# A change to a kernel

A Trainium2 kernel in raw Bass. Each change is traced through the code before it is run; then its result is given, and at the end why.

## The inputs

From the reference program:

~~~python
kernel_name = 'mk_sandwich_d1_jaxref_r4_9863d5'
~~~

The reference program's inputs, by name, type and shape:

~~~text
L0_attn_hidden_states: float32 [2, 2048, 1024]
L0_attn_w_qkv: float32 [1536, 1024]
L0_attn_b_qkv: float32 [1536]
L0_attn_w_dense: float32 [1024, 1024]
L0_attn_b_dense: float32 [1024]
L0_ffn_W_base: float32 [1024, 1024]
L0_ffn_b_base: float32 [1024]
L0_ffn_W_router: float32 [8, 1024]
L0_ffn_A: float32 [8, 16, 1024]
L0_ffn_B: float32 [8, 1024, 16]
~~~

## The kernel

This version passes the check below. Parts that the changes do not touch are left out, as marked.

~~~python
from contextlib import ExitStack
import numpy as np
import concourse.bass as bass
from concourse import mybir
F32 = mybir.dt.float32
F32R = mybir.dt.float32r
BF16 = mybir.dt.bfloat16
ALU = mybir.AluOpType
ACT = mybir.ActivationFunctionType
AX = mybir.AxisListType
P = 128
BATCH, SEQ, HID = 2, 2048, 1024
HEADS, GROUPS = 32, 8
HD = HID // HEADS
QPG = HEADS // GROUPS
EXPERTS, RANK = 8, 16
ER = EXPERTS * RANK
KC = HID // P
TG = 512
NTG = BATCH * SEQ // TG
TPG = TG // P
UPB = SEQ // TG
QK_TILES = GROUPS + GROUPS * HD // P
BLOCK, LOCAL, VERT = 64, 16, 8
BPT = P // BLOCK
LT = LOCAL // BPT
EPS = 1e-5
SM_SCALE = 1.0 / HD
NEG = -1.0e30
CREDIT = 16
def max_segments(tile):
    end = (tile + 1) * P
    if tile < LT:
        start, pieces = 0, []
        while end - start > 0:
            width = (end - start) % 512 or 512
            pieces.append((start, width))
            start += width
        return pieces
    start = (tile - LT) * P + BLOCK
    return [(start, BLOCK)] + [(start + BLOCK + i * 512, 512) for i in range(2)]
def has_vertical(tile):
    return tile > (VERT - 1) // BPT + LT
def edge_is_vertical(tile):
    return (BPT * (tile - LT) + 2) % VERT == 0
def steps_of(unit):
    first = unit * TPG
    last = first + TPG - 1
    steps = []
    for key in range(0, last + 1):
        lo = max(key, first)
        full = min(key + LT - 1, last)
        start = (lo - first) * P
        mid = max(full - first + 1, 0) * P if full >= lo else start
        end = mid
        if first <= key + LT <= last:
            end = mid + (P if edge_is_vertical(key + LT) else BLOCK)
        if (BPT * key + 2) % VERT == 0 and has_vertical(last) and key + LT < last:
            end = TG
        if end > start:
            steps.append((key, start, mid, end))
# ... lines 62 to 67 stand in the diff
        ps = lambda name: ctx.enter_context(nc.psum_tensor(name, [P, 512], F32))
        sem = lambda name: ctx.enter_context(nc.semaphore(name))
        wqk = sb("wqk", [P, KC, QK_TILES * P])
        wv = sb("wv", [P, KC, GROUPS * HD])
        bqk = sb("bqk", [P, QK_TILES])
        bv = sb("bv", [P, GROUPS * HD])
        idn = sb("idn_p", [P, P])
        xin = sb("xin", [P, TPG, HID])
        stats = sb("stats_p", [P, TPG, 2, 6])
        mean_var = sb("mean_var_p", [P, TPG, 2])
        var_eps = sb("var_eps_p", [P, TPG])
        minus_half = sb("minus_half_p", [P, TPG])
        rstd = sb("rstd_p", [P, TPG])
        xn = [sb(f"xn{i}", [P, HID]) for i in range(2)]
        x_t = [sb(f"x_t{i}", [P, KC, TG]) for i in range(2)]
        cos_sin = [sb(f"cos_sin{i}", [P, 2, TG]) for i in range(2)]
        raw = [sb(f"raw{i}", [P, TG]) for i in range(2)]
        swapped = [sb(f"swapped{i}", [P, TG]) for i in range(2)]
        with_cos = [sb(f"with_cos{i}", [P, TG]) for i in range(2)]
        with_sin = [sb(f"with_sin{i}", [P, TG]) for i in range(2)]
        turned = [sb(f"turned{i}", [P, TG]) for i in range(2)]
        hi = [sb(f"hi{i}", [P, TG], F32R) for i in range(2)]
        lo = [sb(f"lo{i}", [P, TG], F32R) for i in range(2)]
        v_sb = [sb(f"v_sb{i}", [P, GROUPS * HD]) for i in range(2)]
        ps_t = [ps(f"ps_t{i}") for i in range(2)]
        ps_qk = [ps(f"ps_qk{i}") for i in range(4)]
        ps_v = [ps(f"ps_v{i}") for i in range(2)]
        passed = sem("passed_p")
        weights_in = sem("weights_in")
        consts_in = sem("consts_in")
        wv_in = sem("wv_in")
        x_in = [sem(f"x_in{t}") for t in range(TPG)]
        rope_in = [sem(f"rope_in{i}") for i in range(2)]
        stats_done = sem("stats_done")
        aggr_done = sem("aggr_done")
        eps_done = sem("eps_done")
        rstd_done = sem("rstd_done")
        xn_done = sem("xn_done")
        tr_done = sem("tr_done")
        xt_done = sem("xt_done")
        qk_done = sem("qk_done")
        raw_done = sem("raw_done")
        swap_done = sem("swap_done")
        cos_done = sem("cos_done")
        sin_done = sem("sin_done")
        turned_done = sem("turned_done")
        hi_done = sem("hi_done")
        lo_done = sem("lo_done")
        vps_done = sem("vps_done")
        v_done = sem("v_done")
        qk_stored = [sem(f"qk_stored{i}") for i in range(2)]
        v_stored = [sem(f"v_stored{i}") for i in range(2)]
        def x_tile(n, t):
# ... lines 121 to 134 left out
        def _(sp):
# ... lines 136 to 138 left out
            sp.dma_start(idn[:], ident).then_inc(consts_in, 16)
# ... lines 140 to 150 left out
            def body(n, j, last):
                if not last:
                    sp.dma_start(cos_sin[1 - j][:], rope[bass.ds(n + 1, 1)].rearrange("o p a s -> (o p) a s")
                                 ).then_inc(rope_in[1 - j], 16)
                for r in range(QK_TILES):
# ... lines 156 to 164 left out
                    if r in MOVE_AT and not last and not (isinstance(n, int) and n + 2 > LAST):
                        t = MOVE_AT.index(r)
# ... lines 167 to 177 left out
        def _(pool):
# ... lines 179 to 186 left out
            def body(n, j, last):
                pool.wait_ge(rope_in[j], table_loads(n, j))
                if not last:
# ... lines 190 to 198 left out
        def _(act):
            act.sem_inc(raw_done, CREDIT)
            act.sem_inc(xt_done, CREDIT)
            def move(n, t, buf):
                for half in range(2):
                    act.wait_ge(tr_done, (n * TPG + t) * 2 + half + 1)
                    act.activation(x_t[buf][:, half * 4:half * 4 + 4, t * P:(t + 1) * P],
                                   ps_t[half][:].rearrange("p (k s) -> p k s", k=4),
                                   ACT.Copy).then_inc(xt_done, 1)
# ... lines 208 to 210 left out
            def body(n, j, last):
                def split_hi(r):
# ... lines 213 to 215 left out
                    act.activation(hi[r % 2][:], turned[r % 2][:], ACT.Copy,
                                   scale=SM_SCALE if r < GROUPS else 1.0).then_inc(hi_done, 1)
                for r in range(QK_TILES + 2):
# ... lines 219 to 226 left out
                    if r in MOVE_AT and not last:
                        move(n + 1, MOVE_AT.index(r), 1 - j)
            loop_groups(act, body)
        @block.vector
        def _(dve):
# ... lines 232 to 235 left out
            def group_stats(n):
                for t in range(TPG):
                    dve.wait_ge(x_in[t], (n + 1) * 16)
                    for half in range(2):
                        last = dve.bn_stats(stats[:, t, half, :], xin[:, t, half * 512:(half + 1) * 512])
                    last.then_inc(stats_done, 1)
                for t in range(TPG):
                    dve.wait_ge(stats_done, n * TPG + t + 1)
                    dve.sem_inc(passed, 1)
                    last = dve.bn_aggr(mean_var[:, t, :], stats[:, t].rearrange("p a b -> p (a b)"))
                last.then_inc(aggr_done, 1)
# ... lines 247 to 259 left out
            def body(n, j, last):
                dve.wait_ge(rope_in[j], table_loads(n, j))
                if not last:
                    group_stats(n + 1)
                for r in range(QK_TILES + 3):
# ... lines 265 to 274 left out
                    if r >= 3:
                        q = r - 3
                        dve.wait_ge(hi_done, n * QK_TILES + q + 1)
                        dve.scalar_tensor_tensor(lo[q % 2][:], turned[q % 2][:],
# ... lines 279 to 281 left out
                    if 1 <= r <= QK_TILES:
# ... lines 283 to 286 left out
                        dve.tensor_tensor(turned[(r - 1) % 2][:], with_cos[(r - 1) % 2][:],
                                          with_sin[(r - 1) % 2][:], ALU.add).then_inc(turned_done, 1)
                    if r in NORM_AT and not last:
                        normalise(n + 1, NORM_AT.index(r))
# ... lines 291 to 297 left out
        def _(pe):
            def transposes(n, t):
                pe.wait_ge(xn_done, n * TPG + t + 1)
                for half in range(2):
                    pe.wait_ge(xt_done, (n * TPG + t - 1) * 2 + half + 1 + CREDIT)
                    for c in range(4):
                        k = half * 4 + c
                        last = pe.transpose(ps_t[half][:, c * P:(c + 1) * P],
                                            xn[t % 2][:, k * P:(k + 1) * P], idn[:])
                    last.then_inc(tr_done, 1)
# ... lines 308 to 312 left out
            def body(n, j, last):
                pe.wait_ge(xt_done, (n + 1) * TPG * 2 + CREDIT)
                for r in range(QK_TILES):
# ... lines 316 to 321 left out
                    if r in MOVE_AT and not last:
                        transposes(n + 1, MOVE_AT.index(r))
# ... lines 324 to 330 left out
def attend(nc, masks, ident, q_hi, q_lo, k_hi, k_lo, v_in, o_out, sum_out, finish_weights):
    STEPS = [steps_of(u) for u in range(UPB)]
    NS = [len(s) for s in STEPS]
    CHUNKS = [[(tl, h, c) for h in range(QPG) for tl in range(TPG)
               for c in range(len(max_segments(u * TPG + tl)))] for u in range(UPB)]
    NCH = [len(c) for c in CHUNKS]
    UNITS = 2 * UPB
    step0 = [sum(NS[w % UPB] for w in range(u)) for u in range(UNITS + 1)]
    chunk0 = [sum(NCH[w % UPB] for w in range(u)) for u in range(UNITS + 1)]
    fixes = [[s for s in STEPS[u] if s[0] >= u * TPG or s[3] > s[2]] for u in range(UPB)]
    fix0 = [sum(len(fixes[w % UPB]) * QPG for w in range(u)) for u in range(UNITS + 1)]
    BODY_STEPS, BODY_CHUNKS, BODY_FIXES = step0[-1], chunk0[-1], fix0[-1]
    assert BODY_STEPS % 2 == 0 and all(n % 2 == 0 for n in NCH)
    BODIES = BATCH * GROUPS // 2
    with ExitStack() as ctx:
        sb = lambda name, shape, dt=F32: ctx.enter_context(nc.sbuf_tensor(name, shape, dt))
        ps = lambda name: ctx.enter_context(nc.psum_tensor(name, [P, 512], F32))
        sem = lambda name: ctx.enter_context(nc.semaphore(name))
        kp = [sb(f"kp{i}", [P, SEQ], F32R) for i in range(2)]
        qp = [sb(f"qp{i}", [P, QPG, TG], F32R) for i in range(4)]
        v1 = [sb(f"v1_{i}", [P, SEQ // P, 2 * HD]) for i in range(2)]
        probs = [[sb(f"probs{i}_{h}", [P, TG]) for h in range(QPG)] for i in range(2)]
        part_max = sb("part_max", [P, QPG * TPG, 3])
        neg_max = [sb(f"neg_max{i}", [P, QPG * TPG]) for i in range(2)]
        max_row = [sb(f"max_row{i}", [QPG * TPG, P], F32R) for i in range(2)]
        o_sb = [sb(f"o_sb{i}", [P, 2, TG]) for i in range(2)]
        idn = sb("idn_a", [P, P])
        idn_bf = sb("idn_bf", [P, P], BF16)
        mask_f = sb("mask_f", [P, P + BLOCK])
        mask_bf = sb("mask_bf", [P, P + BLOCK], BF16)
        ps_max = [ps(f"ps_max{i}") for i in range(2)]
        ps_s = [ps(f"ps_s{h}") for h in range(QPG)]
        ps_o = [ps(f"ps_o{i}") for i in range(2)]
        passed = sem("passed_a")
        consts_in = sem("consts_in_a")
        consts_bf = sem("consts_bf")
        ones_set = sem("ones_set")
        q_in = [sem(f"q_in{i}") for i in range(4)]
        k_in = [sem(f"k_in{i}") for i in range(2)]
        v_in_s = [sem(f"v_in{i}") for i in range(2)]
        row_in = [sem(f"row_in{i}") for i in range(2)]
        chunk_done = sem("chunk_done")
        reduced = sem("reduced")
        neg_done = sem("neg_done")
        rowt_done = sem("rowt_done")
        row_done = sem("row_done")
        scores_done = sem("scores_done")
        exp_done = sem("exp_done")
        fix_done = sem("fix_done")
        pv_done = sem("pv_done")
        o_done = sem("o_done")
        o_stored = [sem(f"o_stored{i}") for i in range(2)]
        weights3_in = sem("weights3_in")
        block = ctx.enter_context(nc.Block())
        def body_groups(n):
            b = n >> 2
            if not isinstance(n, int):
                b.max_val = BATCH - 1
            return b, (n & 3) * 2
        def load_q(sp, n, u):
            b, g = body_groups(n)
            blk = (b * UPB + u % UPB) * GROUPS + g + u // UPB
            for part, src in ((0, q_hi), (1, q_hi), (2, q_lo)):
                sp.dma_start(qp[u % 4][part * HD:(part + 1) * HD].bitcast(F32),
                             src[bass.ds(blk, 1)].rearrange("o (h d) s -> (o d) h s", h=QPG).bitcast(F32)
                             ).then_inc(q_in[u % 4], 16)
        def load_kv(sp, n, j):
            b, g = body_groups(n)
            for part, src in ((0, k_hi), (1, k_lo), (2, k_hi)):
                sp.dma_start(kp[j][part * HD:(part + 1) * HD].rearrange("d (n s) -> d n s", n=UPB).bitcast(F32),
                             src.rearrange("(n g) d s -> n g d s", g=GROUPS)[bass.ds(b * UPB, UPB), bass.ds(g + j, 1)]
                             .rearrange("n o d s -> (o d) n s").bitcast(F32)
                             ).then_inc(k_in[j], 16)
# ... lines 404 to 436 stand in the diff
            body(BODIES - 1, True)
        @block.sync
        def _(sp):
            for i in range(2):
                sp.sem_inc(row_in[i], CREDIT)
                sp.sem_inc(o_stored[i], CREDIT)
            sp.dma_start(idn[:], ident).then_inc(consts_in, 16)
            sp.dma_start(mask_f[:], masks).then_inc(consts_in, 16)
            def put_row(u, n):
                sp.wait_ge(row_done, n * UNITS + u + 1 + CREDIT)
                sp.dma_start(qp[u % 4][3 * HD:3 * HD + 1].bitcast(F32), max_row[u % 2][:].bitcast(F32)
                             ).then_inc(row_in[u % 2], 16)
            def store_o(n, u):
                sp.wait_ge(o_done, (n * UNITS + u + 1) * 2 + CREDIT)
                b, g = body_groups(n)
                blk = (b * UPB + u % UPB) * GROUPS + g + u // UPB
                for hh in range(2):
                    for dst, first, size in ((o_out, 0, HD), (sum_out, HD, 1)):
                        sp.dma_start(dst[bass.ds(blk, 1)].rearrange("o (i h d) s -> h (o d) i s", i=2, h=2)[hh],
                                     o_sb[u % 2][hh * 2 * HD + first:hh * 2 * HD + first + size]
                                     ).then_inc(o_stored[u % 2], 16)
            load_kv(sp, 0, 0)
# ... lines 459 to 479 stand in the diff
            loop_bodies(sp, body)
            for i in range(2):
                sp.wait_ge(o_stored[i], CREDIT + BODIES * UNITS // 2 * 64)
        @block.gpsimd
        def _(pool):
            for j in range(2):
                pool.memset(v1[j][:, :, HD:2 * HD], 1.0).then_inc(ones_set, 1)
            def body(n, last):
                for u in range(UNITS):
                    for s, (key, start, mid, end) in enumerate(STEPS[u % UPB]):
                        step = step0[u] + s
                        if (key, start, mid, end) not in fixes[u % UPB]:
                            continue
                        for h in range(QPG):
                            pool.wait_ge(exp_done, (n * BODY_STEPS + step) * QPG + h + 1)
                            pool.sem_inc(passed, 1)
                            p = probs[step % 2][h]
                            if key >= (u % UPB) * TPG:
                                pool.affine_select(out=p[:, start:start + P], in_=p[:, start:start + P],
                                                   compare_op=ALU.is_ge, fill=0.0, base=0,
                                                   pattern=[[1, P]], channel_multiplier=-1
                                                   ).then_inc(fix_done, 1)
                            else:
                                pool.affine_select(out=p[:, mid:end], in_=p[:, mid:end],
                                                   compare_op=ALU.is_ge, fill=0.0, base=-BLOCK,
                                                   pattern=[[0, end - mid]], channel_multiplier=1
                                                   ).then_inc(fix_done, 1)
            loop_bodies(pool, body)
        @block.scalar
        def _(act):
            act.sem_inc(row_done, CREDIT)
# ... lines 511 to 543 stand in the diff
        def _(dve):
            dve.sem_inc(reduced, CREDIT)
            dve.sem_inc(neg_done, CREDIT)
            dve.wait_ge(consts_in, 32)
            dve.tensor_copy(idn_bf[:], idn[:]).then_inc(consts_bf, 1)
# ... lines 549 to 584 stand in the diff
                start, width = segs[seg]
                k = kp[(u // UPB) % 2]
                bank = ps_max[c % 2]
                if c == 0:
                    pe.wait_ge(q_in[u % 4], n * 96 + (u // 4 + 1) * 48)
                    if u % UPB == 0:
                        pe.wait_ge(k_in[(u // UPB) % 2], n * 48 + (u // UNITS + 1) * 48)
                if row_unit is not None:
                    pe.wait_ge(row_done, n * UNITS + row_unit + 1 + CREDIT)
                pe.wait_ge(reduced, n * BODY_CHUNKS + first_chunk(u) + c - 1 + CREDIT)
                diag = seg == len(segs) - 1
                edge = tile >= LT and seg == 0 and not edge_is_vertical(tile)
                lhs = qp[u % 4][0:3 * HD, h, tl * P:(tl + 1) * P]
                if seg == 0 and has_vertical(tile):
                    vert = (VERT - 1) * BLOCK
                    step = start - vert
                    rhs = k[0:3 * HD, vert:vert + 2 * step].rearrange("p (a b) -> p a b", a=2)[:, :, 0:BLOCK]
                    mm = pe.matmul(bank[:, 0:2 * BLOCK], lhs, rhs, start=True, stop=not edge)
                    at = BLOCK
                else:
                    mm = pe.matmul(bank[:, 0:width], lhs, k[0:3 * HD, start:start + width],
                                   start=True, stop=not (edge or diag))
                    at = 0
                if edge:
                    mm = pe.matmul(bank[:, at:at + BLOCK], idn_bf[:], mask_bf[:, P:P + BLOCK],
                                   start=False, stop=True)
                if diag:
# ... lines 612 to 621 stand in the diff
                j, step = (u // UPB) % 2, u // UNITS * BODY_STEPS + step0[u % UNITS] + s
                if s == 0:
                    pe.wait_ge(row_in[u % 2], (n * (UNITS // 2) + u // 2 + 1) * 16 + CREDIT)
                if step > 0:
                    pe.wait_ge(exp_done, (n * BODY_STEPS + step - 1) * QPG + h + 1)
                pe.matmul(ps_s[h][:, start:end], kp[j][0:3 * HD + 1, key * P:(key + 1) * P],
                          qp[u % 4][0:3 * HD + 1, h, start:end], start=True, stop=True
                          ).then_inc(scores_done, 1)
            def context(u, s, h, n):
                key, start, mid, end = STEPS[u % UPB][s]
                if (key, start, mid, end) in fixes[u % UPB]:
                    before = len([x for x in STEPS[u % UPB][:s] if x in fixes[u % UPB]])
                    pe.wait_ge(fix_done, n * BODY_FIXES + fix0[u] + before * QPG + h + 1)
                pe.wait_ge(exp_done, (n * BODY_STEPS + step0[u] + s) * QPG + h + 1)
                if s == 0:
                    if u % UPB == 0:
                        pe.wait_ge(v_in_s[u // UPB], n * 16 + 16)
                    pe.wait_ge(o_done, (n * UNITS + u - 1) * 2 + h // 2 + 1 + CREDIT)
                rows = slice((h % 2) * 2 * HD, (h % 2 + 1) * 2 * HD)
                mm = pe.matmul(ps_o[h // 2][rows, start:end], v1[(u // UPB) % 2][:, key, :],
# ... lines 642 to 691 stand in the diff
    with ExitStack() as ctx:
        sb = lambda name, shape, dt=F32: ctx.enter_context(nc.sbuf_tensor(name, shape, dt))
        ps = lambda name, width=512: ctx.enter_context(nc.psum_tensor(name, [P, width], F32))
        sem = lambda name: ctx.enter_context(nc.semaphore(name))
        two = lambda name, shape: [sb(f"{name}{i}", shape) for i in range(2)]
        idn = sb("idn_f", [P, P])
        bd, bb = sb("bd", [P, HID]), sb("bb", [P, HID])
        rev = sb("rev", [P, EXPERTS])
        minus_half = sb("minus_half_f", [P, 1])
        ctx_t, inv, xt = two("ctx_t", [P, KC, P]), two("inv", [P, KC, P]), two("x_res", [P, HID])
        a_sb, y_sb, x1 = two("a_sb", [P, HID]), two("y_sb", [P, HID]), two("x1_", [P, HID])
        xn2, x2_t = two("xn2_", [P, HID]), two("x2_t", [P, KC, P])
        f_sb, z_sb, out_sb = two("f_sb", [P, HID]), two("z_sb", [P, HID]), two("out_sb", [P, HID])
        stats = [two(f"stats{k}_", [P, 2, 6]) for k in range(3)]
        mean_var = [two(f"mean_var{k}_", [P, 2]) for k in range(3)]
        var_eps = [two(f"var_eps{k}_", [P, 1]) for k in range(3)]
        rstd = [two(f"rstd{k}_", [P, 1]) for k in range(3)]
        shift = [two(f"shift{k}_", [P, 1]) for k in range(3)]
        logits, top, first, second = (two(f"{k}_", [P, EXPERTS]) for k in ("logits", "top", "first", "second"))
        score, best = two("score", [P, EXPERTS]), two("best", [P, 1])
        gap, expo, half, w1, w2 = (two(f"{k}_", [P, 1]) for k in ("gap", "expo", "half", "w1", "w2"))
        comb, hw, hw_t = two("comb", [P, EXPERTS]), two("hw", [P, ER]), two("hw_t", [P, P])
        ps_d, ps_f = ps("ps_d", HID), ps("ps_f", HID)
        ps_x = [ps(f"ps_x{i}") for i in range(2)]
        ps_ra, ps_h = ps("ps_ra"), ps("ps_h")
        passed = sem("passed_f")
        consts_in = sem("consts_in_f")
        sums_in = sem("sums_in")
        sums_inv = sem("sums_inv")
        inv_kept = sem("inv_kept")
        half_set = sem("half_set")
        o_loaded = [sem(f"o_loaded{i}") for i in range(2)]
        inv_loaded = [sem(f"inv_loaded{i}") for i in range(2)]
        x_loaded = [sem(f"x_loaded{i}") for i in range(2)]
        out_stored = [sem(f"out_stored{i}") for i in range(2)]
        ctx_done = sem("ctx_done")
        dense_done = sem("dense_done")
        a_done = sem("a_done")
        eps_done = [sem(f"eps_done{k}") for k in range(3)]
        rstd_done = [sem(f"rstd_done{k}") for k in range(3)]
        shift_done = [sem(f"shift_done{k}") for k in range(3)]
        y_done = sem("y_done")
        x1_done = sem("x1_done")
        xn2_done = sem("xn2_done")
        x2_turned = sem("x2_turned")
        x2_moved = sem("x2_moved")
        ra_done = sem("ra_done")
        gap_done = sem("gap_done")
        expo_done = sem("expo_done")
        hw_done = sem("hw_done")
        hwt_turned = sem("hwt_turned")
        hwt_done = sem("hwt_done")
        ffn_done = sem("ffn_done")
# ... lines 745 to 758 left out
        def _(sp):
# ... lines 760 to 762 left out
            sp.dma_start(idn[:], ident).then_inc(consts_in, 16)
# ... lines 764 to 770 left out
            def load(n, t):
# ... lines 772 to 776 left out
                for h in range(QPG):
# ... lines 778 to 795 left out
        def _(pool):
# ... lines 797 to 818 left out
        def _(act):
            act.sem_inc(x2_moved, CREDIT)
            act.sem_inc(hwt_done, CREDIT)
            def affine(k, src, dst, n, t, done):
                n, i = n + t // TPG, t % 2
                act.wait_ge(shift_done[k], n * TPG + t % TPG + 1)
                act.activation(dst[i][:], src[i][:], ACT.Identity, bias=shift[k][i][:],
                               scale=rstd[k][i][:]).then_inc(done, 1)
            affine(0, a_sb, y_sb, 0, 0, y_done)
            def body(n, t, rest):
                i = t % 2
                for half_ in range(2):
                    act.wait_ge(x2_turned, (n * TPG + t) * 2 + half_ + 1)
                    act.activation(x2_t[i][:, half_ * 4:half_ * 4 + 4, :],
                                   ps_x[half_][:].rearrange("p (k s) -> p k s", k=4), ACT.Copy
# ... lines 834 to 837 left out
                act.activation(hw_t[i][:], ps_h[:, 0:P], ACT.Copy).then_inc(hwt_done, 1)
# ... lines 839 to 844 left out
        def _(dve):
# ... lines 846 to 848 left out
            count = [0]
            def link(ins, n):
                ins.then_inc(chain if n is not None else chain_first, 1)
                count[0] += 1
                if n is None:
                    dve.wait_ge(chain_first, count[0])
                else:
                    dve.wait_ge(chain, n * LINKS_PER_BODY + count[0])
# ... lines 857 to 892 left out
            def router(n, t):
# ... lines 894 to 898 left out
                def one_hot(dst, values, value):
                    link(dve.scalar_tensor_tensor(score[i][:], values, value, rev[:],
                                                  op0=ALU.is_equal, op1=ALU.mult), n)
                    link(dve.reduce_max(best[i][:], score[i][:], AX.X), n)
                    link(dve.tensor_scalar(dst[i][:], score[i][:], best[i][:], None, ALU.is_equal), n)
                one_hot(first, logits[i][:], top[i][:, 0:1])
                link(dve.scalar_tensor_tensor(logits[i][:], first[i][:], -3.0e38, logits[i][:],
# ... lines 906 to 910 left out
                link(dve.tensor_scalar(half[i][:], expo[i][:], 1.0, 0.5, ALU.add, ALU.mult), n)
                link(dve.reciprocal(w1[i][:], half[i][:]), n)
                link(dve.tensor_tensor(w2[i][:], w1[i][:], expo[i][:], ALU.mult), n)
                link(dve.tensor_scalar(comb[i][:], first[i][:], w1[i][:], None, ALU.mult), n)
# ... lines 915 to 937 left out
            def body(n, t, rest):
                if t == 0:
                    count[0] = 0
# ... lines 941 to 948 left out
                assert t < TPG - 1 or rest == 0 or count[0] == LINKS_PER_BODY, count
            loop_tiles(dve, body)
        @block.tensor
        def _(pe):
# ... lines 953 to 965 left out
            def body(n, t, rest):
# ... lines 967 to 970 left out
                for half_ in range(2):
                    pe.wait_ge(x2_moved, (tile - 1) * 2 + half_ + 1 + CREDIT)
                    for c in range(4):
                        k = half_ * 4 + c
                        mm = pe.transpose(ps_x[half_][:, c * P:(c + 1) * P],
                                          xn2[i][:, k * P:(k + 1) * P], idn[:])
# ... lines 977 to 989 left out
                pe.transpose(ps_h[:, 0:P], hw[i][:], idn[:]).then_inc(hwt_turned, 1)
# ... lines 991 to 996 left out
def build(nc, x, w_qk, b_qk, w_v, b_v, w_dense, b_dense, w_base, b_base, w_ra, b_lora, rope, ident,
          masks, rev_index, out):
    kept = lambda name, shape, dt: nc.dram_tensor(name, shape, dt, kind="Internal").ap()
    q_hi, q_lo = (kept(f"q_{k}", [NTG * GROUPS, QPG * HD, TG], F32R) for k in ("hi", "lo"))
    k_hi, k_lo = (kept(f"k_{k}", [NTG * GROUPS, HD, TG], F32R) for k in ("hi", "lo"))
    v_all = kept("v_all", [BATCH * SEQ, GROUPS * HD], F32)
    o_all = kept("o_all", [NTG * GROUPS, QPG * HD, TG], F32)
    sums = kept("sums", [NTG * GROUPS, QPG, TG], F32)
    inv_sums = kept("inv_sums", [NTG * GROUPS, QPG, TG], F32)
    k_tiles = [k.rearrange("(a g) d s -> a (g d) s", g=P // HD) for k in (k_hi, k_lo)]
    project(nc, x, w_qk, b_qk, w_v, b_v, rope, ident, q_hi, q_lo, k_tiles[0], k_tiles[1], v_all)
    with ExitStack() as ctx:
        sb = lambda name, shape: ctx.enter_context(nc.sbuf_tensor(name, shape, F32))
# ... lines 1010 to 1014 left out
        loads.append((bl[:], b_lora))
        attend(nc, masks, ident, q_hi, q_lo, k_hi, k_lo, v_all, o_all, sums, loads)
        finish(nc, (wd, wb, wra, bl), x, b_dense, b_base, rev_index, ident, o_all, sums, inv_sums, out)
def rope_table():
    half = np.arange(0, HD, 2, dtype=np.float32) / np.float32(HD)
    inv_freq = (np.float32(1.0) / np.power(np.float32(1000000.0), half)).astype(np.float32)
# ... lines 1021 to 1027 left out
def kernel(L0_attn_hidden_states, L0_attn_w_qkv, L0_attn_b_qkv, L0_attn_w_dense, L0_attn_b_dense,
# ... lines 1029 to 1032 left out
    w = arr(L0_attn_w_qkv).reshape(GROUPS, QPG + 2, HD, HID)
    b = arr(L0_attn_b_qkv).reshape(GROUPS, QPG + 2, HD)
    w_qk = np.concatenate([w[:, :QPG].reshape(-1, HID), w[:, QPG].reshape(-1, HID)]).T
    b_qk = np.concatenate([b[:, :QPG].reshape(-1), b[:, QPG].reshape(-1)]).reshape(QK_TILES, P).T
    lora_a = arr(L0_ffn_A).reshape(ER, HID)
    masks = np.zeros((P, P + BLOCK), np.float32)
    masks[:, :P][np.triu_indices(P, 1)] = NEG
    masks[P // 2:, P:] = NEG
    given = {
# ... lines 1042 to 1044 left out
        "w_v": w[:, QPG + 1].reshape(-1, HID).T,
        "b_v": b[:, QPG + 1].reshape(-1),
# ... lines 1047 to 1057 left out
    given = {k: np.ascontiguousarray(v) for k, v in given.items()}
    nc = bacc.Bacc("TRN2", target_bir_lowering=False, num_devices=1)
    aps = [nc.dram_tensor(f"{k}_dram", v.shape, F32, kind="ExternalInput").ap() for k, v in given.items()]
    out = nc.dram_tensor("out_dram", [BATCH * SEQ, HID], F32, kind="ExternalOutput").ap()
    build(nc, *aps, out)
    result = run_bass_kernel_spmd(nc, [{f"{k}_dram": v for k, v in given.items()}], core_ids=[0])
    return result.results[0]["out_dram"].reshape(BATCH, SEQ, HID)
~~~

## The check

Each version is built for the chip and then run in the instruction-level simulator with its race detector on. The run must end, and the outputs must be finite and agree with the reference within bounds. A version can fail by a data race, a semaphore race, a deadlock, NaN or inf, wrong values, a read of memory that it has not written, or a refusal by the build. The simulator fills memory that was never written with NaN and refuses most reads of bytes that still belong to an earlier tile.

## Change 1, to the kernel above

~~~diff
--- before.py
+++ after.py
@@ -62,6 +62,57 @@
     steps.sort(key=lambda s: (s[0] != first, s[0]))
     assert steps[0][1] == 0 and steps[0][2] == TG
     return steps
+def bank_width(tile, seg):
+    width = max_segments(tile)[seg][1]
+    return width + BLOCK if seg == 0 and has_vertical(tile) else width
+SLOTS = 6
+def interleave(steps, chunks):
+    LEAD, FIXED_STEP, FIXED_CHUNK = 0.38, 250, 60
+    places, now = [], 0
+    for u in range(UPB):
+        for s, (_, start, _, end) in enumerate(steps[u]):
+            span = end - start + FIXED_STEP
+            places += [(now + span * slot / SLOTS, u, s, slot) for slot in range(SLOTS)]
+            now += span
+    cost = [bank_width(u * TPG + tl, seg) + FIXED_CHUNK for u in range(UPB) for tl, _, seg in chunks[u]]
+    order = [(u, c) for u in range(UPB) for c in range(len(chunks[u]))]
+    slots = [[[[] for _ in range(SLOTS)] for _ in steps[u]] for u in range(UPB)]
+    rows = [{} for _ in range(UPB)]
+    first, spent = [], 0
+    waiting = []
+    def place(time):
+        wrap = time < 0
+        time += now if wrap else 0
+        index = next(i for i, p in enumerate(places) if p[0] >= time or i == len(places) - 1)
+        return wrap, places[index][1:]
+    for (u, c), width in zip(order, cost):
+        time = (spent / sum(cost) - LEAD) * now
+        spent += width
+        wrap, (pu, ps, slot) = place(time)
+        slots[pu][ps][slot].append((u + (UPB if wrap else 0), c))
+        if c == len(chunks[u]) - 1:
+            waiting.append((time + now / 60, u))
+        if wrap:
+            first.append(("chunk", u, c))
+    both = [(time - now, u, s, slot, True) for time, u, s, slot in places] + [(*p, False) for p in places]
+    for time, unit in waiting:
+        _, u, s, _, wrap = next(p for p in both if p[0] >= time and p[3] == 0 and p[2] + 1 < len(steps[p[1]]))
+        assert s not in rows[u]
+        rows[u][s] = unit + (UPB if wrap else 0)
+    base = [sum(len(c) for c in chunks[:u]) for u in range(UPB)]
+    base += [base[u] + sum(len(c) for c in chunks) for u in range(UPB)]
+    for u in range(UPB):
+        for s in rows[u]:
+            later = [x for pu in range(u, UPB) for ps in range(s if pu == u else 0, len(steps[pu]))
+                     for sl in slots[pu][ps] for x in sl]
+            later = later or [(x[0] + UPB, x[1]) for x in slots[0][0][0]]
+            unit, c = later[0]
+            rows[u][s] = (rows[u][s], base[unit] + c)
+    turned = sorted((r[0] - UPB, r[1] - base[UPB]) for row in rows for r in row.values() if r[0] >= UPB)
+    for unit, count in reversed(turned):
+        at = [i for i, e in enumerate(first) if e[0] == "chunk" and base[e[1]] + e[2] == count]
+        first.insert(at[0] if at else len(first), ("row", unit, count))
+    return slots, rows, first
 def project(nc, x, w_qk, b_qk, w_v, b_v, rope, ident, q_hi, q_lo, k_hi, k_lo, v_out):
     with ExitStack() as ctx:
         sb = lambda name, shape, dt=F32: ctx.enter_context(nc.sbuf_tensor(name, shape, dt))
@@ -404,33 +455,16 @@
             sp.dma_start(v1[j][:, :, 0:HD],
                          v_in[bass.ds(b * SEQ, SEQ), bass.ds((g + j) * HD, HD)].rearrange("(t p) d -> p t d", p=P)
                          ).then_inc(v_in_s[j], 16)
-        EARLY = 4
-        HEAD = EARLY + 12
-        STREAM = [[(2, EARLY, HEAD)], [(1, HEAD, NCH[2])], [(1, 0, NCH[3])],
-                  [(1, 0, NCH[0]), (2, 0, NCH[1]), (3, 0, EARLY)]]
-        ROWS = [[], [(1, NCH[2] - HEAD)], [(1, NCH[3])],
-                [(1, NCH[0] + EARLY), (2, NCH[0] + NCH[1] + EARLY)]]
-        def plan_of(v):
-            stream = [(ahead, c) for ahead, a, z in STREAM[v] for c in range(a, z)]
-            steps = NS[v] if not ROWS[v] else NS[v] - 2
-            weight = [end - start for _, start, _, end in STEPS[v][:steps]]
-            rows, done, slots = {}, 0, []
-            left = list(ROWS[v])
-            for s in range(NS[v]):
-                if left and s < NS[v] - 1 and done >= left[0][1] and s not in rows:
-                    rows[s] = left.pop(0)[0]
-                upto = len(stream) * sum(weight[:s + 1]) // sum(weight)
-                take = stream[done:upto - upto % 2]
-                done += len(take)
-                slots.append([take[i * len(take) // 4:(i + 1) * len(take) // 4] for i in range(4)])
-            assert done == len(stream) and not left, (v, done, left)
-            return slots, rows
-        PLANS = [plan_of(v) for v in range(UPB)]
-        def bank_width(tile, seg):
-            width = max_segments(tile)[seg][1]
-            return width + BLOCK if seg == 0 and has_vertical(tile) else width
         def first_chunk(u):
             return u // UNITS * BODY_CHUNKS + chunk0[u % UNITS]
+        slots, rows, first = interleave(STEPS, CHUNKS)
+        def chunks_in(u, last):
+            return [(w + u - u % UPB, c) for step in slots[u % UPB] for slot in step for w, c in slot
+                    if not (last and w + u - u % UPB >= UNITS)]
+        def rows_in(u, last):
+            ahead = u // UPB * (BODY_CHUNKS // 2)
+            return {s: (w + u - u % UPB, count + ahead) for s, (w, count) in rows[u % UPB].items()
+                    if not (last and w + u - u % UPB >= UNITS)}
         def loop_bodies(eng, body):
             with eng.Fori(0, BODIES - 1) as n:
                 body(n, False)
@@ -459,21 +493,21 @@
             for u in range(3):
                 load_q(sp, 0, u)
             load_kv(sp, 0, 1)
-            put_row(0, 0)
-            put_row(1, 0)
+            for what, unit, _ in first:
+                if what == "row":
+                    put_row(unit, 0)
             def body(n, last):
                 for u in range(UNITS):
                     if not (last and u + 3 >= UNITS):
                         sp.wait_ge(scores_done, (n * BODY_STEPS + step0[u]) * QPG + CREDIT)
                         load_q(sp, n + (u + 3) // UNITS, (u + 3) % UNITS)
                     if u == UPB and not last:
-                        sp.wait_ge(pv_done, n * BODY_STEPS + step0[UPB] + CREDIT)
+                        sp.wait_ge(pv_done, (n * BODY_STEPS + step0[UPB]) * 2 + CREDIT)
                         load_kv(sp, n + 1, 0)
                     if u > 0:
                         store_o(n, u - 1)
-                    if not (last and u + 1 == UNITS):
-                        for ahead, _ in ROWS[u % UPB]:
-                            put_row(u + ahead, n)
+                    for unit, _ in rows_in(u, last).values():
+                        put_row(unit, n)
                 store_o(n, UNITS - 1)
                 if not last:
                     load_kv(sp, n + 1, 1)
@@ -511,33 +545,37 @@
             act.sem_inc(o_done, CREDIT)
             for dst, src in finish_weights:
                 act.dma_start(dst, src).then_inc(weights3_in, 16)
-            def row(u, n):
+            def row(u, n, bank):
                 act.wait_ge(rowt_done, n * UNITS + u + 1)
                 act.wait_ge(row_in[u % 2], (n * (UNITS // 2) + u // 2) * 16 + CREDIT)
-                act.activation(max_row[u % 2][:], ps_max[0][0:QPG * TPG, 0:P], ACT.Copy
+                act.activation(max_row[u % 2][:], ps_max[bank][0:QPG * TPG, 0:P], ACT.Copy
                                ).then_inc(row_done, 1)
-            def out(u, n):
-                act.wait_ge(pv_done, n * BODY_STEPS + step0[u + 1] + CREDIT)
-                act.wait_ge(o_stored[u % 2], (n * (UNITS // 2) + u // 2) * 64 + CREDIT)
-                for i in range(2):
-                    act.activation(o_sb[u % 2][:, i, :], ps_o[i][:], ACT.Copy).then_inc(o_done, 1)
-            row(0, 0)
-            row(1, 0)
+            def out(u, n, i):
+                act.wait_ge(pv_done, (n * BODY_STEPS + step0[u + 1]) * 2 - 1 + i + CREDIT)
+                if i == 0:
+                    act.wait_ge(o_stored[u % 2], (n * (UNITS // 2) + u // 2) * 64 + CREDIT)
+                act.activation(o_sb[u % 2][:, i, :], ps_o[i][:], ACT.Copy).then_inc(o_done, 1)
+            for what, unit, count in first:
+                if what == "row":
+                    row(unit, 0, count % 2)
             def body(n, last):
                 for u in range(UNITS):
-                    final = last and u + 1 == UNITS
+                    turned = rows_in(u, last)
                     for s, (key, start, mid, end) in enumerate(STEPS[u % UPB]):
                         step = step0[u] + s
-                        act.wait_ge(pv_done, n * BODY_STEPS + step - 1 + CREDIT)
                         for h in range(QPG):
+                            if h % 2 == 0:
+                                act.wait_ge(pv_done, (n * BODY_STEPS + step - 2) * 2 + h // 2 + 1 + CREDIT)
                             act.wait_ge(scores_done, (n * BODY_STEPS + step) * QPG + h + 1 + CREDIT)
                             act.activation(probs[step % 2][h][:, start:end], ps_s[h][:, start:end],
                                            ACT.Exp).then_inc(exp_done, 1)
-                            if h == 0 and s - 1 in PLANS[u % UPB][1] and not final:
-                                row(u + PLANS[u % UPB][1][s - 1], n)
-                        if s == 0 and u > 0:
-                            out(u - 1, n)
-                out(UNITS - 1, n)
+                            if h == 0 and s - 1 in turned:
+                                unit, count = turned[s - 1]
+                                row(unit, n, count % 2)
+                            if s == 0 and u > 0 and h % 2:
+                                out(u - 1, n, h // 2)
+                out(UNITS - 1, n, 0)
+                out(UNITS - 1, n, 1)
             loop_bodies(act, body)
             act.wait_ge(weights3_in, 16 * len(finish_weights))
         @block.vector
@@ -549,36 +587,34 @@
             dve.tensor_copy(mask_bf[:], mask_f[:]).then_inc(consts_bf, 1)
             for j in range(2):
                 dve.memset(kp[j][3 * HD:3 * HD + 1, :].bitcast(F32), 1.0).then_inc(ones_set, 1)
-            def maxima(u, n, a, z):
-                if a == 0:
+            def maxima(u, n, c):
+                if c == 0:
                     dve.wait_ge(neg_done, n * UNITS + u + CREDIT)
                 chunk_n = n * BODY_CHUNKS + first_chunk(u)
-                for c in range(a, z):
-                    tl, h, seg = CHUNKS[u % UPB][c]
-                    width = bank_width((u % UPB) * TPG + tl, seg)
-                    dve.wait_ge(chunk_done, chunk_n + c + 1)
-                    dve.reduce_max(part_max[:, h * TPG + tl, seg:seg + 1], ps_max[c % 2][:, 0:width],
-                                   AX.X).then_inc(reduced, 1)
-                if z == NCH[u % UPB]:
+                tl, h, seg = CHUNKS[u % UPB][c]
+                width = bank_width((u % UPB) * TPG + tl, seg)
+                dve.wait_ge(chunk_done, chunk_n + c + 1)
+                dve.reduce_max(part_max[:, h * TPG + tl, seg:seg + 1], ps_max[c % 2][:, 0:width],
+                               AX.X).then_inc(reduced, 1)
+                if c == NCH[u % UPB] - 1:
                     n_seg = len(max_segments((u % UPB) * TPG))
-                    dve.wait_ge(reduced, chunk_n + z + CREDIT)
+                    dve.wait_ge(reduced, chunk_n + c + 1 + CREDIT)
                     dve.wait_ge(row_done, n * UNITS + u - 1 + CREDIT)
                     dve.tensor_reduce(neg_max[u % 2][:], part_max[:, :, 0:n_seg], AX.X, ALU.max,
                                       negate=True).then_inc(neg_done, 1)
-            maxima(0, 0, 0, NCH[0])
-            maxima(1, 0, 0, NCH[1])
-            maxima(2, 0, 0, EARLY)
+            for what, unit, c in first:
+                if what == "chunk":
+                    maxima(unit, 0, c)
             def body(n, last):
                 for u in range(UNITS):
-                    if not (last and u + 1 == UNITS):
-                        for ahead, a, z in STREAM[u % UPB]:
-                            maxima(u + ahead, n, a, z)
+                    for unit, c in chunks_in(u, last):
+                        maxima(unit, n, c)
             loop_bodies(dve, body)
         @block.tensor
         def _(pe):
             pe.sem_inc(scores_done, CREDIT)
             pe.sem_inc(pv_done, CREDIT)
-            def chunk(u, c, n, row_unit=None):
+            def chunk(u, c, n, row_unit):
                 tl, h, seg = CHUNKS[u % UPB][c]
                 tile = (u % UPB) * TPG + tl
                 segs = max_segments(tile)
@@ -612,10 +648,11 @@
                     mm = pe.matmul(bank[:, width - P:width], idn_bf[:], mask_bf[:, 0:P],
                                    start=False, stop=True)
                 mm.then_inc(chunk_done, 1)
-            def turn_row(u, n, chunks):
+            def turn_row(u, n, count, last):
                 pe.wait_ge(neg_done, n * UNITS + u + 1 + CREDIT)
-                pe.wait_ge(reduced, n * BODY_CHUNKS + chunks - 1 + CREDIT)
-                pe.transpose(ps_max[0][0:QPG * TPG, 0:P], neg_max[u % 2][:], idn[:]
+                pe.wait_ge(reduced, n * BODY_CHUNKS + (min(count, BODY_CHUNKS + 1) if last else count)
+                           - 1 + CREDIT)
+                pe.transpose(ps_max[count % 2][0:QPG * TPG, 0:P], neg_max[u % 2][:], idn[:]
                              ).then_inc(rowt_done, 1)
             def scores(u, s, h, n):
                 key, start, mid, end = STEPS[u % UPB][s]
@@ -642,50 +679,47 @@
                                probs[(step0[u] + s) % 2][h][:, start:end],
                                start=(s == 0), stop=(s == NS[u % UPB] - 1), skip_group_check=True,
                                tile_position=(0, (h % 2) * 2 * HD))
-                if h == QPG - 1:
+                if h % 2:
                     mm.then_inc(pv_done, 1)
             pe.wait_ge(consts_bf, 2)
             pe.wait_ge(ones_set, 4)
-            for c in range(NCH[0]):
-                chunk(0, c, 0)
-            for c in range(NCH[1]):
-                if c == EARLY:
-                    turn_row(0, 0, first_chunk(1) + c)
-                chunk(1, c, 0, 0 if c == EARLY else None)
-            for c in range(EARLY):
-                chunk(2, c, 0)
-            turn_row(1, 0, first_chunk(2) + EARLY)
+            row_unit = None
+            for what, unit, c in first:
+                if what == "row":
+                    turn_row(unit, 0, c, False)
+                    row_unit = unit
+                else:
+                    chunk(unit, c, 0, row_unit)
+                    row_unit = None
             for h in range(QPG):
                 scores(0, 0, h, 0)
+            row_before = row_unit
             def body(n, last):
-                row_unit = 1
+                row_unit = row_before
                 for u in range(UNITS):
-                    final = last and u + 1 == UNITS
-                    slots, rows = PLANS[u % UPB]
+                    turned = rows_in(u, last)
                     for s in range(NS[u % UPB]):
-                        for slot in range(4):
-                            for h in (slot // 2 * 2, slot // 2 * 2 + 1):
-                                if slot % 2:
-                                    context(u, s, h, n)
-                                elif s + 1 < NS[u % UPB]:
+                        for half in range(2):
+                            for h in (half * 2, half * 2 + 1):
+                                if s + 1 < NS[u % UPB]:
                                     scores(u, s + 1, h, n)
-                                elif not final:
+                                elif not (last and u + 1 == UNITS):
                                     scores(u + 1, 0, h, n)
-                            if final:
-                                continue
-                            if slot == 0 and s in rows:
-                                row_unit = u + rows[s]
-                                ahead, c = next(x for sl in plan_after(u, s) for x in sl)
-                                turn_row(row_unit, n, first_chunk(u + ahead) + c)
-                            for ahead, c in slots[s][slot]:
-                                chunk(u + ahead, c, n, row_unit)
-                                row_unit = None
-            def plan_after(u, s):
-                for later in range(UPB):
-                    for step, slots in enumerate(PLANS[(u + later) % UPB][0]):
-                        if later or step >= s:
-                            for slot in slots:
-                                yield [(later + ahead, c) for ahead, c in slot]
+                                if h == 0 and s in turned:
+                                    row_unit = turned[s][0]
+                                    turn_row(row_unit, n, turned[s][1], last)
+                                row_unit = chunks(u, slots[u % UPB][s][half * 3 + h % 2], n, last, row_unit)
+                            context(u, s, half * 2, n)
+                            context(u, s, half * 2 + 1, n)
+                            row_unit = chunks(u, slots[u % UPB][s][half * 3 + 2], n, last, row_unit)
+                assert last or row_unit == row_before
+            def chunks(u, some, n, last, row_unit):
+                for w, c in some:
+                    unit = w + u - u % UPB
+                    if not (last and unit >= UNITS):
+                        chunk(unit, c, n, row_unit)
+                        row_unit = None
+                return row_unit
             loop_bodies(pe, body)
 def finish(nc, weights, x, b_dense, b_base, rev_index, ident, o_in, sum_in, inv_dram, out):
     w_dense, w_base, w_ra, b_lora = weights
~~~

### Trace

1. The hunks, in order.
- Hunk 1 adds `bank_width`, `SLOTS = 6` and `interleave`, which computes `slots`, `rows` and `first`.
- Hunk 2 removes `STREAM`, `ROWS` and `plan_of`, and adds `chunks_in` and `rows_in`.
- Hunk 3 (sync) takes `put_row` calls from `first` and `rows_in`; the `pv_done` unit becomes two per step.
- Hunk 4 (scalar) gives `row` a `ps_max` bank, splits `out` by half, and waits on `pv_done` per half.
- Hunk 5 (vector) makes `maxima` handle one chunk.
- Hunk 6 (tensor) lets `turn_row` pick bank `count % 2` with a clipped `reduced` wait.
- Hunk 7 (tensor) increments `pv_done` at odd h, and issues the body by halves with six slots.

2. Constants. P=128, TG=512, TPG=4, UPB=4, UNITS=8, LT=8, BPT=2. `max_segments` gives 1, 2, 3, 3 segments per tile in units 0 to 3, so NCH = 16, 32, 48, 48, half a body is 144 chunks, and BODY_CHUNKS is 288. Every NCH is even, so global chunk parity equals `c % 2`.

3. Costs in `interleave`, with 60 per chunk.
- Unit 0: 4·(1280+240) = 6080.
- Unit 1: 4·(3328+480) = 15232.
- Unit 2: 4·(4·1088+720) = 20288.
- Unit 3, where `has_vertical` holds for tiles 12 to 15: 4·(4·1152+720) = 21312.
- The sum is 62912.

4. Steps, with 250 added to each span.
- Unit 0: spans 512, 384, 256, 128; total 2280.
- Unit 1: five of 512, then 384, 256, 128; total 5328.
- Unit 2: key 8 first (512), then keys 0, 1, 2 (64, 192, 320), keys 3 to 7 (512 each), then 384, 256, 128. That is 12 steps, 4416+3000 = 7416.
- Unit 3: key 12 first, key 3 (vertical, 512), then 64, 192, 320, key 7 (512), keys 8 to 11 (512), 384, 256, 128. That is 13 steps, 4928+3250 = 8178.
- The units start at 0, 2280, 7608 and 15024, and `now` = 23202. BODY_STEPS is 74, which is even.

5. PSUM banks of `ps_max`. Can `turn_row` overwrite a chunk still being reduced? It waits `reduced` for `count - 1`, so chunk count-2, the last user of bank `count % 2`, is reduced. The next chunk waits `row_done` through `row_unit`, so the transpose is not overwritten before the scalar engine copies it. In the last body no more than 288 reductions arrive; `min(count, BODY_CHUNKS + 1) - 1` asks for at most 288. This closes.

6. `pv_done` now counts two per step. The exp of step k, half i waits for `(k - 2) * 2 + i + 1`, which is the context half that read `probs[k % 2]` for those heads. `out(u, n, i)` waits `step0[u + 1] * 2 - 1 + i`, the last step's half i. Sync's kp/v1 wait is scaled by 2 as well. Accounting is consistent.

7. Query buffers. The furthest chunk ahead in a half is at the end of unit 3: fraction 1+0.38, which lies in unit 6, u+3. `load_q(u + 3)` is issued at the start of unit u, before its `put_row`s, and `chunk` waits `q_in`. No cycle arises there.

8. Placement of rows. Each unit's row time is the start time of its last chunk plus now/60 = 386.7. The last chunk of every unit costs 572.
- Unit 0: (5508/62912 − 0.38)·23202 ≈ −6785, plus 387 gives −6398, that is 16804 wrapped. Unit 3's s=3 starts at 15024+1838 = 16862, so `rows[3][3]` = 4.
- Unit 1: −1168+387 = −781, that is 22421. Unit 3's s=11 starts at 22318, which is too early; s=12 is last and excluded by `p[2] + 1 < len(...)`. The search goes to unit 0, s=0, not wrapped: `rows[0][0]` = 1. Scores of unit 1 are needed only at unit 0's last step (s=3), so this is in time.
- Unit 2: (41028/62912 − 0.38)·23202 ≈ 6314, plus 387 gives 6701. Unit 1's s=6 starts at 2280+4444 = 6724, and 6+1<8, so `rows[1][6]` = 2. It precedes s=7, where `scores(2, 0)` is issued.

9. Unit 3: (62340/62912 − 0.38)·23202 ≈ 14174, plus 387 gives 14561. Unit 2's last step s=11 starts at 15024−378 = 14646, and s=10 at 14646−506 = 14140. Step 10 is before 14561, so it fails `p[0] >= time`. Step 11 fails `p[2] + 1 < len(steps[p[1]])` since 12 < 12 is false. The next slot-0 place is unit 3, s=0 at 15024, so `rows[3][0]` = 3, not wrapped. The assert `s not in rows[u]` does not object, since `rows[3]` holds only s=3 and s=0. Nothing in `interleave` compares the chosen place with the unit that needs it.

10. Is row 3 needed before unit 3, s=0? In the body at u=2, s=11, `s + 1 < NS[2]` is false, so PE issues `scores(3, 0, 0, n)`. With s == 0 it waits `row_in[1] >= (0 * 4 + 3 // 2 + 1) * 16 + CREDIT`, that is 32+16 = 48 in the first trip. `row_in[1]` starts at 16 by CREDIT and gets 16 from `put_row(1)`, reaching 32. The other 16 must come from `put_row(3)`.

11. Who supplies it? `put_row(3)` waits `row_done` for unit 3. The scalar engine's `row(3, n, bank)` waits `rowt_done >= 4`. That increment comes from `turn_row(3, ...)`, which PE issues only at u=3, s=0, after the blocked matmul in its own stream. PE waits on an instruction behind itself. Could the prologue have turned row 3? `first` takes only rows with `r[0] >= UPB`, which is unit 4 turned into 0, so only row 0 is there. The cycle stands in the first trip, on every schedule.

12. Remaining places. Row 0 in the prologue goes before the unit-1 chunk whose count matches, and the `at` lookup finds it. The scalar row at step s+1, h=0 needs scores issued before `turn_row`, so the other rows have no such cycle. The DVE `neg_max` wait on `row_done` for unit u−2 holds.

13. Weighing. Bank and semaphore accounting closes, and no unordered access was found before the stop. The row of unit 3 lands one step too late: `scores(3, 0)` waits on a row that the same PE stream turns afterwards. The forecast is a deadlock in the first body of `attend`, certain rather than schedule-dependent.

Verdict before the run: it deadlocks (chance of passing: 4 in 100).

### Result

The version deadlocked.

~~~text
DeadlockException: Deadlock detected!
simulate(): machine quiescent with 7 timeline(s) still parked — deadlock:
  Core 0: PE waits for SP, SP waits for ACT, ACT waits for PE.
  The program has branches, so an instruction said to be still to come may never run.
  Core 0: PE is stuck at I-19218 (FusedRegOps, just before kernel.py:664): row_in1 (Sem144) is 32 and must be >= 48. SP I-3159 (DMACopy, kernel.py:481) adds 16 on each pass of its loop, and SP is stuck in that loop at I-18935; 7 more instructions would add to it.
  Core 0: SP is stuck at I-18935 (FusedRegOps, just before kernel.py:489): o_done (Sem154) is 20 and must be >= 22. ACT I-5659 (Activation, kernel.py:557) adds 1 on each pass of its loop, and ACT is stuck in that loop at I-6237; 31 more instructions would add to it.
  Core 0: ACT is stuck at I-6237 (Activation, kernel.py:570): scores_done (Sem150) is 112 and must be >= 113. PE I-10562 (Matmult, kernel.py:664) adds 1 on each pass of its loop, and PE is stuck in that loop at I-19218; 587 more instructions would add to it.
  Core 0: DVE is stuck at I-9069 (TensorReduce, kernel.py:597): chunk_done (Sem145) is 146 and must be >= 147. PE I-10580 (Matmult, kernel.py:641) adds 1 on each pass of its loop, and PE is stuck in that loop at I-19218; 520 more instructions would add to it.
  Core 0: PL is stuck at I-4055 (EventSemaphore, just before kernel.py:532): exp_done (Sem151) is 96 and must be >= 97. ACT I-5517 (Activation, kernel.py:570) adds 1 on each pass of its loop, and ACT is stuck in that loop at I-6237; 591 more instructions would add to it.
~~~

## Trying a fix

Steps 9 to 11 of the trace found it: PE is stuck in `scores(3, 0, 0, n)` with `row_in1` at 32 and 48 needed. The missing 16 is `put_row(3)`, behind `turn_row(3, ...)` in `rows[3][0]`. A larger `LEAD` must bring it to `rows[2][10]`.

~~~diff
--- before.py
+++ after.py
@@ -68,5 +68,5 @@
 SLOTS = 6
 def interleave(steps, chunks):
-    LEAD, FIXED_STEP, FIXED_CHUNK = 0.38, 250, 60
+    LEAD, FIXED_STEP, FIXED_CHUNK = 0.41, 250, 60
     places, now = [], 0
     for u in range(UPB):
@@ -98,5 +98,5 @@
     for time, unit in waiting:
         _, u, s, _, wrap = next(p for p in both if p[0] >= time and p[3] == 0 and p[2] + 1 < len(steps[p[1]]))
-        assert s not in rows[u]
+        assert s not in rows[u] and (u - UPB if wrap else u) < unit
         rows[u][s] = unit + (UPB if wrap else 0)
     base = [sum(len(c) for c in chunks[:u]) for u in range(UPB)]
~~~

Unit 3's row time becomes about 13865, before step 10 of unit 2 at 14140, and its last chunk goes earlier still. Rows land at `rows[3][2]`, `rows[3][11]`, `rows[1][5]` and `rows[2][10]`, so the new assert holds. Row 1 moves into the prologue, after its chunks. No chunk runs more than three units ahead, so `load_q` still precedes it. The remaining risk is a fault the early deadlock hid. Chance of passing: 86 in 100.

The patched version passed the check.

The pass bears out the cause and shows that the new assert held; the two hunks were not tested apart, and no chip ran them. It cures the fault. "must bring it to `rows[2][10]`" is too strong: step 10 is the last usable step, and an earlier one after unit 3's last chunk would do. The larger lead puts more chunks and the first trip's turn of row 1 into the prologue; later trips turn it at the end of the body before. The assert guards later shapes.

## Why change 1 failed

An engine must not wait on work that needs its own later instruction; the code and the message both show it. The earlier passing kernel had the same `row_in` wait, protected by the `NS[v] - 2` weighting, `s < NS[v] - 1` and an assert on `left`. A chip would hang too: the Trainium skill's page "Debugging Trainium Hangs" names unsatisfiable semaphore waits as a cause.

The trace in hindsight. The forecast was right, and steps 8 to 11 decided it. Step 11's cycle, through `turn_row(3, ...)`, is real, but SP and ACT parked at waits that they meet earlier: SP stops at `store_o(n, 2)` before `put_row(3)`, and ACT at the exp of step 24 before `row(3, ...)`. Both follow from the same placement. Step 13 is false in "lands one step too late": a turn at step 11 would also follow `scores(3, 0, 0, n)`, so step 10 is the last usable one and unit 3's step 0 is two later. The patched version ran to the end, so the bank, `pv_done` and query-buffer accounting of steps 5 to 7 met no objection there, with the placements that the larger `LEAD` gives.

To carry over. When hand-placed row turns are replaced by a computed schedule, work out each placement in numbers and compare it with the first instruction on the same engine that needs the result, including the filter that skips a unit's last step.
